# A change to a kernel

A Trainium2 kernel in Tile for eight cores. Each change is traced through the code before it is run; then its result is given, and at the end why.

## The inputs

From the reference program:

~~~python
kernel_name = 'mk_early_fusion_d1_tok_img768_r4_f15a4a'
~~~

The reference program's inputs, by name, type and shape, before any split over the cores:

~~~text
x: bfloat16 [64, 3, 224, 224]
txt: bfloat16 [64, 128, 192]
L0_tok_ln_gamma: bfloat16 [3840]
L0_tok_ln_beta: bfloat16 [3840]
L0_tok_W: bfloat16 [3840, 192]
L0_tok_b: bfloat16 [192]
L0_attn_norm_scale: bfloat16 [192]
L0_attn_norm_bias: bfloat16 [192]
L0_attn_W_attn: bfloat16 [192, 576]
L0_attn_b_attn: bfloat16 [576]
L0_attn_W_proj: bfloat16 [192, 192]
L0_attn_b_proj: bfloat16 [192]
L0_attn_sinks: bfloat16 [12]
L0_attn_rezero: bfloat16 [1]
L0_ffn_slots: bfloat16 [64, 192]
L0_ffn_scale: bfloat16 [64]
L0_ffn_fc1_weight: bfloat16 [64, 192, 768]
L0_ffn_fc1_bias: bfloat16 [64, 768]
L0_ffn_fc2_weight: bfloat16 [64, 768, 192]
L0_ffn_fc2_bias: bfloat16 [64, 192]
L0_ffn_norm_weight: bfloat16 [192]
~~~

## The kernel

This version passes the check below. Parts that the changes do not touch are left out, as marked.

~~~python
import numpy as np
import ml_dtypes
import concourse.bass as bass
import concourse.tile as tile
from concourse import mybir
from concourse.libnrt import PhysicalAddress, get_dma_mask_from_physical, logical_to_physical_core_id
F32 = mybir.dt.float32
BF = mybir.dt.bfloat16
AF = mybir.ActivationFunctionType
OP = mybir.AluOpType
AX = mybir.AxisListType
GROUPS = [list(range(8))]
ALL = ("core_a", "core_b", "hbm")
T = 324
NB = 8
HB = 4
LMAX = 1e37
EPS = 1e-5
Q = 128
TP = 384
SHIFT = 112.0 * float(np.log(2.0))
def input_shard_spec():
    return {
        "x": (ALL, None, None, None),
        "txt": (ALL, None, None),
        "L0_ffn_fc1_weight": (ALL, None, None),
        "L0_ffn_fc1_bias": (ALL, None),
        "L0_ffn_fc2_weight": (ALL, None, None),
        "L0_ffn_fc2_bias": (ALL, None),
    }
def _consts():
# ... lines 32 to 73 left out
    tab = np.tile(np.concatenate([c, s], 0), (4, 1)).astype(np.float32)
# ... lines 75 to 79 left out
def kernel(tc, ins, outs):
    nc = tc.nc
    out = outs[0]
    ins = {k: v[tuple(slice(None) for _ in v.shape)] for k, v in ins.items()}
    pe, ve, sc, gp, sy = nc.tensor, nc.vector, nc.scalar, nc.gpsimd, nc.sync
# ... lines 85 to 91 left out
    with pers as P1, wk as W:
        sc.preload_act_table_set("natural_log_exp_and_others")
        P0 = p0.__enter__()
        PS = ps.__enter__()
        def pm(shape, dt=F32, tag="m"):
            return PS.tile(shape, dt, name=tag, tag=tag)
        x = ins["x"]
        wr = P0.tile([128, 2, 15, 192], BF, name="wr")
        gam = P1.tile([128, 2, 15], BF, name="gam")
        bet = P1.tile([128, 2, 15], BF, name="bet")
        cb = P1.tile([128, cb_np.shape[1]], BF, name="cbt")
        xr = P0.tile([112, 3, 16, 224], BF, name="xr")
        tb = P0.tile([112, 2, 3, 224], BF, name="tb")
        gp.memset(tb[:], 0.0)
        sy.dma_start(out=gam[:], in_=ins["L0_tok_ln_gamma"].rearrange("(f p k) -> p f k", f=2, k=15))
# ... lines 107 to 112 left out
        sy.dma_start(out=cb[:], in_=cb_d[:, :])
        sc.dma_start(out=tb[1:112, 0], in_=xr[0:111, :, 15, :])
        sc.dma_start(out=tb[0:111, 1], in_=xr[1:112, :, 0, :])
        eye = cb[:, 0:128]
        S1, S2, S3, S3X, S4, S4X, DUP = [cb[:, 128 * i:128 * (i + 1)] for i in range(1, 8)]
        ZL, ZR = cb[:, 1024:1208], cb[:, 1208:1392]
        ZT, ZB = cb[:, 1392:1568], cb[:, 1568:1744]
        SEL, IROW, ZERO, wcnt = cb[:, 1744:1872], cb[:, 1872:2076], cb[:, 2076:2204], cb[:, 2204:2212]
        tabh = P1.tile([128, T + 10], F32, name="tabt")
        sy.dma_start(out=tabh[:], in_=tab_d[:, :])
        tab = tabh[:, 0:T]
        sy.dma_start(out=bet[:], in_=ins["L0_tok_ln_beta"].rearrange("(f p k) -> p f k", f=2, k=15))
        tokb = P1.tile([1, 192], BF, name="tokb")
        sy.dma_start(out=tokb[:], in_=ins["L0_tok_b"].unsqueeze(0))
        txa = P1.tile([128, NB, 194], BF, name="txa")
        gp.memset(txa[:], 0.0)
        txb = P0.tile([68, NB, 192], BF, name="txb")
        sc.dma_start(out=txa[0:60, :, 0:192], in_=ins["txt"][:, 0:60, :].rearrange("b t d -> t b d"))
        sc.dma_start(out=txb[:], in_=ins["txt"][:, 60:128, :].rearrange("b t d -> t b d"))
        wa1 = P0.tile([128, 576], BF, name="wa1")
        wa2 = P0.tile([128, 576], BF, name="wa2")
        gp.memset(wa2[:], 0.0)
        sy.dma_start(out=wa1[:], in_=ins["L0_attn_W_attn"][0:128, :])
        sy.dma_start(out=wa2[64:128, :], in_=ins["L0_attn_W_attn"][128:192, :])
        sy.dma_start(out=wa2[0:1, :], in_=ins["L0_attn_b_attn"].unsqueeze(0))
        col = P1.tile([128, 4], BF, name="col")
        gp.memset(col[:], 0.0)
        gp.memset(col[0:1, 3:4], 1.0)
        for j, k in ((0, "L0_attn_norm_scale"), (2, "L0_attn_norm_bias")):
            v = ins[k].unsqueeze(1)
            sc.dma_start(out=col[:, j:j + 1], in_=v[0:128, :])
            sc.dma_start(out=col[64:128, j + 1:j + 2], in_=v[128:192, :])
        wp1r = P0.tile([128, 192], BF, name="wp1r")
        wp2r = P0.tile([128, 192], BF, name="wp2r")
        bpr = P0.tile([128, 192], BF, name="bpr")
        gp.memset(wp2r[0:64], 0.0)
        sy.dma_start(out=wp1r[:], in_=ins["L0_attn_W_proj"][0:128, :])
        sy.dma_start(out=wp2r[64:128, :], in_=ins["L0_attn_W_proj"][128:192, :])
        sy.dma_start(out=bpr[:], in_=ins["L0_attn_b_proj"].unsqueeze(0).broadcast_to((128, 192)))
        rz = P1.tile([128, 1], BF, name="rz")
        sc.dma_start(out=rz[:], in_=ins["L0_attn_rezero"].unsqueeze(0).broadcast_to((128, 1)))
        slr = P0.tile([64, 192], BF, name="slr")
        sc.dma_start(out=slr[:], in_=ins["L0_ffn_slots"][:, :])
        ssc = P1.tile([64, 1], BF, name="ssc")
        sc.dma_start(out=ssc[:], in_=ins["L0_ffn_scale"].unsqueeze(1))
        nwb = P1.tile([128, 192], BF, name="nwb")
        sy.dma_start(out=nwb[:], in_=ins["L0_ffn_norm_weight"].unsqueeze(0).broadcast_to((128, 192)))
        snk = P1.tile([128, 12], BF, name="snk")
        sy.dma_start(out=snk[:], in_=ins["L0_attn_sinks"].unsqueeze(0).broadcast_to((128, 12)))
        gw = P0.tile([128, 30, 192], BF, name="gw")
        ve.tensor_tensor(out=gw[:, :, 0:192], in0=wr[:].rearrange("p f k d -> p (f k) d"),
                         in1=gam[:].rearrange("p f k -> p (f k)").unsqueeze(2).broadcast_to((128, 30, 192)), op=OP.mult)
        ones = P1.tile([128, 128], BF, name="ones")
        gp.memset(ones[:], 1.0)
        onesf = P1.tile([1, 128], F32, name="onesf")
        gp.memset(onesf[:], 1.0)
        cm = pm([128, 192])
        for i in range(30):
            pe.matmul(cm[:], lhsT=ones[:], rhs=gw[:, i, :], start=(i == 0), stop=(i == 29))
        cmn = P1.tile([128, 192], F32, name="cmn")
        ve.tensor_scalar(out=cmn[:], in0=cm[:], scalar1=-1.0 / 3840, scalar2=None, op0=OP.mult)
# ... lines 174 to 177 left out
        brs = P1.tile([1, 192], F32, name="brs")
        ve.tensor_tensor(out=brs[:], in0=br[:], in1=tokb[:], op=OP.add)
        gp.memset(onesf[:, 68:128], 0.0)
        brow = P1.tile([Q, 2, 192], F32, name="brow")
        for i in range(2):
            brb = pm([Q, 192])
            pe.matmul(brb[:], lhsT=(onesf[:, 0:1].broadcast_to((1, Q)) if i == 0 else onesf[:, 0:Q]), rhs=brs[:], start=True, stop=True)
            ve.tensor_copy(out=brow[:, i, :], in_=brb[:])
        weff = P1.tile([128, 8, 194], BF, name="weff")
        gp.memset(weff[:], 0.0)
        gp.tensor_copy(out=weff[:, :, 192], in_=wcnt)
        def g_(f, k):
            return gw[:, f * 15 + k, :]
        def fin_w(psw, g, n):
            ve.scalar_tensor_tensor(out=weff[:n, g, 0:192], in0=cmn[:n, 0:192], scalar=tabh[:n, T + 2 + g:T + 3 + g],
                                    in1=psw[:n, 0:192], op0=OP.mult, op1=OP.add)
        for f in range(2):
            for c in range(3):
                psw = pm([128, 192])
                mats = [(eye, f, c), (S1, f, 3 + c), (S2, f, 6 + c), (S3, f, 9 + c), (S4, f, 12 + c)]
                mats.append((S3X, 1, 9 + c) if f == 0 else (S4X, 0, 12 + c))
                for i, (m, ff, k) in enumerate(mats):
                    pe.matmul(psw[:], lhsT=m, rhs=g_(ff, k), start=(i == 0), stop=(i == 5))
                fin_w(psw, c * 2 + f, 128)
        for g in (6, 7):
            psw = pm([128, 192])
            if g == 6:
                mats = [(ZL[:, 88 - o:184 - o], f, 3 + c) for c in range(3) for f in range(2) for o in (c * 16 + f * 8,)]
                mats += [(ZR[:, 88 - o:184 - o], f, 6 + c) for c in range(3) for f in range(2) for o in (48 + c * 16 + f * 8,)]
            else:
                mats = [(ZT[:, 80 - o:176 - o], 0, 9 + c) for c in range(3) for o in (c * 16,)]
                mats += [(ZB[:, 80 - o:176 - o], 1, 12 + c) for c in range(3) for o in (48 + c * 16,)]
# ... lines 210 to 212 left out
        XT = P1.tile([128, 8, NB, 196], BF, name="XT")
        psq = PS.tile([128, 16], F32, name="y", tag="y", bufs=1)
        rows = xr[:].rearrange("p c r w -> p (c r) w")
        for g in range(8):
            n = 128 if g < 6 else 96
            xg = P0.tile([112, 14, 128], BF, name="xg", bufs=3)
# ... lines 219 to 232 left out
            tp = [PS.tile([128, 1024], BF, name="s", tag="s", bufs=4) for j in range(2)]
            for w in range(14):
                pe.transpose(tp[w // 7][:n, (w % 7) * 112:(w % 7) * 112 + 112], xg[:, w, 0:n], eye[:112, :112])
            xq = P0.tile([128, NB, 196], BF, name="xq", bufs=2)
# ... lines 237 to 245 left out
        ssq = P1.tile([128, 16], F32, name="ssq")
        ve.memset(ssq[:], 1.0 - EPS)
        ve.tensor_scalar(out=ssq[:, 0:16:2], in0=psq[:, 0:16:2], scalar1=1.0 / 3840, scalar2=None, op0=OP.mult)
        ve.tensor_scalar(out=ssq[:68, 1:16:2], in0=psq[:68, 1:16:2], scalar1=1.0 / 3840, scalar2=None, op0=OP.mult)
        nscol = P1.tile([128, 2], F32, name="nscol")
        ve.tensor_copy(out=nscol[:], in_=col[:, 0:2])
        wsc = []
        wraw = []
        for ci, (wa, kn, kr) in enumerate(((wa1, 128, 128), (wa2, 128, 128))):
            raw = P0.tile([kr, 24, 32], BF, name="raw%d" % ci)
# ... lines 256 to 259 left out
            s = P1.tile([128, 24 * 32], BF, name="ws%d" % ci)
# ... lines 261 to 265 left out
        qkb = P1.tile([128, 6], F32, name="qkb")
# ... lines 267 to 270 left out
        ve.tensor_scalar(out=qkb[:, 0:3], in0=pb[:, 0:3], scalar1=0.25, scalar2=None, op0=OP.mult)
        ve.tensor_copy(out=qkb[:, 3:6], in_=pb[:, 3:6])
        wv1 = P1.tile([128, 192], BF, name="wv1")
        wv2 = P1.tile([128, 192], BF, name="wv2")
        gp.tensor_scalar(out=wv1[:], in0=wa1[:, 384:576], scalar1=nscol[:, 0:1], scalar2=None, op0=OP.mult)
        gp.tensor_scalar(out=wv2[:], in0=wa2[:, 384:576], scalar1=nscol[:, 1:2], scalar2=None, op0=OP.mult)
# ... lines 277 to 279 left out
        bv = P1.tile([128, 192], F32, name="bv")
        ve.tensor_copy(out=bv[:], in_=pv[:])
        rzf = P1.tile([128, 1], F32, name="rzf")
        ve.tensor_copy(out=rzf[:], in_=rz[:])
        wp1 = P1.tile([128, 192], BF, name="wp1")
        wp2 = P1.tile([128, 192], BF, name="wp2")
        bpb = P1.tile([128, 192], F32, name="bpb")
        gp.tensor_scalar(out=bpb[:], in0=bpr[:], scalar1=rzf[:, 0:1], scalar2=None, op0=OP.mult)
        gp.tensor_scalar(out=wp1[:], in0=wp1r[:], scalar1=rzf[:, 0:1], scalar2=None, op0=OP.mult)
        gp.tensor_scalar(out=wp2[:], in0=wp2r[:], scalar1=rzf[:, 0:1], scalar2=None, op0=OP.mult)
        ngc = P1.tile([128, 12], F32, name="ngc")
        ve.tensor_scalar(out=ngc[:], in0=snk[:], scalar1=-1.0, scalar2=-SHIFT, op0=OP.mult, op1=OP.add)
        sst = P1.tile([64, 4], F32, name="sst")
        sq = P0.tile([64, 192], F32, name="sqs")
        sc.activation(out=sq[:], in_=slr[:], func=AF.Square, accum_out=sst[:, 0:1])
        ve.tensor_scalar(out=sst[:, 1:2], in0=sst[:, 0:1], scalar1=1e-10, scalar2=None, op0=OP.max)
        sc.activation(out=sst[:, 2:3], in_=sst[:, 1:2], func=AF.Ln)
        sc.activation(out=sst[:, 3:4], in_=sst[:, 2:3], func=AF.Exp, scale=-0.5)
        ve.tensor_tensor(out=sst[:, 0:1], in0=sst[:, 3:4], in1=ssc[:], op=OP.mult)
        sln = P0.tile([64, 192], BF, name="sln")
        ve.tensor_scalar(out=sln[:], in0=slr[:], scalar1=sst[:, 0:1], scalar2=None, op0=OP.mult)
# ... lines 301 to 303 left out
        slT = P1.tile([128, 2, 128], BF, name="slT")
        gp.memset(slT[:], 0.0)
        ve.tensor_copy(out=slT[:, 0, 0:64], in_=slp[:, 0:64])
        ve.tensor_copy(out=slT[64:128, 1, 0:64], in_=slp[64:128, 64:128])
        h2 = P1.tile([Q, NB, 3, 192], F32, name="h2")
        gp.memset(h2[:, :, 2, :], 0.0)
        gp.tensor_copy(out=h2[0:68, :, 2, :], in_=txb[:])
# ... lines 311 to 313 left out
        f1a = P2.tile([128, 8, 768], BF, name="f1a")
        f1b = P2.tile([65, 8, 768], BF, name="f1b")
        f2 = P2.tile([128, 8, 6, 192], BF, name="f2")
        b2 = P2.tile([32, 8, 192], BF, name="b2")
        sy.dma_start(out=f1a[:], in_=ins["L0_ffn_fc1_weight"][:, 0:128, :].rearrange("s i o -> i s o"))
        sy.dma_start(out=f1b[0:64], in_=ins["L0_ffn_fc1_weight"][:, 128:192, :].rearrange("s i o -> i s o"))
        sy.dma_start(out=f1b[64:65], in_=ins["L0_ffn_fc1_bias"].unsqueeze(0))
        sy.dma_start(out=f2[:], in_=ins["L0_ffn_fc2_weight"].rearrange("s (p k) d -> p s k d", p=128))
        sy.dma_start(out=b2[:], in_=ins["L0_ffn_fc2_bias"].unsqueeze(0).broadcast_to((32, 8, 192)))
        NZ = 2
        Vt = [P1.tile([Q, 3, 12, 17], BF, name="Vt%d" % i) for i in range(NZ)]
        KRt = [[P1.tile([Q, TP], BF, name="KR%d_%d" % (i, g)) for g in range(3)] for i in range(NZ)]
        PAt = [P1.tile([Q, 4, TP], BF, name="PA%d" % i) for i in range(2)]
        PBt = [P1.tile([Q, 4, T], BF, name="PB%d" % i) for i in range(2)]
        Edt = [P1.tile([Q, TP], BF, name="Ed%d" % i) for i in range(2)]
# ... lines 329 to 336 left out
        yin = [P1.tile([64, HB, 192], BF, name="yin%d" % i) for i in range(2)]
        EcT = P1.tile([64, NB, TP], BF, name="EcT")
        rcs = P1.tile([Q, NB, 3], F32, name="rcs")
        Lall = P1.tile([Q, NB, 3, 12], F32, name="Lall")
        live = {}
        def rsqrt_ln(dst, src, tmp):
            sc.activation(out=tmp, in_=src, func=AF.Ln)
            sc.activation(out=dst, in_=tmp, func=AF.Exp, scale=-0.5)
        def tpose(tp, src, c):
            for i in range(3):
                pe.transpose(tp[:, c * TP + i * Q:c * TP + (i + 1) * Q], src[:, i, c * 64:c * 64 + 128], eye)
        def tevac(eng, tp, c, nm):
            d = W.tile([128, TP], BF, name=nm, bufs=2)
            (sc.copy if eng is sc else eng.tensor_copy)(out=d[:], in_=tp[:, c * TP:(c + 1) * TP])
            return d
        def embed(b, qt="qa", qn=6, zt="z", zn=2):
            pt = pm([Q, 2, 256])
            st = W.tile([Q, 2, 8], F32, name="st")
            mv = W.tile([Q, 3, 8], F32, name="mv")
            bs = W.tile([Q, 3, 6], F32, name="bs")
            for i in range(2):
# ... lines 358 to 360 left out
                for g in range(8):
                    n = 128 if g < 6 else 96
                    pe.matmul(pt[:tn, i, 0:193], lhsT=XT[:n, g, b, t0:t0 + tn], rhs=weff[:n, g, 0:193],
                              start=(g == 0 and i == 0), stop=(g == 7 and i == 0), skip_group_check=True)
# ... lines 365 to 368 left out
                yield
            ve.bn_stats(out=bs[:, 2, :], in_=h2[:, b, 2, :])
            ve.bn_aggr(out=mv[:, 2, 0:2], in_=bs[:, 2, :])
            ve.tensor_scalar(out=st[:, :, 0], in0=pt[:, :, 192], scalar1=1.0 / 3840, scalar2=None, op0=OP.mult)
            ve.tensor_tensor(out=st[:, :, 2], in0=st[:, :, 0], in1=st[:, :, 0], op=OP.mult)
            ve.scalar_tensor_tensor(out=st[:, :, 3], in0=ssq[:Q, 2 * b:2 * b + 2], scalar=EPS, in1=st[:, :, 2], op0=OP.add, op1=OP.subtract)
            yield
            sc.activation(out=st[:, :, 4], in_=st[:, :, 3], func=AF.Ln)
            sc.activation(out=st[:, :, 5], in_=st[:, :, 4], func=AF.Exp, scale=-0.5)
            yield
            for i in range(2):
                ve.scalar_tensor_tensor(out=h2[:, b, i, :], in0=pt[:, i, 0:192], scalar=st[:, i, 5:6],
                                        in1=brow[:, i, :], op0=OP.mult, op1=OP.add)
            yield
            for i in range(2):
                ve.bn_stats(out=bs[:, i, :], in_=h2[:, b, i, :])
            for i in range(2):
                ve.bn_aggr(out=mv[:, i, 0:2], in_=bs[:, i, :])
            ve.tensor_scalar(out=mv[:, :, 2], in0=mv[:, :, 1], scalar1=EPS, scalar2=None, op0=OP.add)
            yield
            sc.activation(out=mv[:, :, 3], in_=mv[:, :, 2], func=AF.Ln)
            sc.activation(out=mv[:, :, 4], in_=mv[:, :, 3], func=AF.Exp, scale=-0.5)
            yield
            z = W.tile([Q, 3, 192], BF, name=zt, bufs=zn)
            for i in range(3):
                ve.tensor_scalar(out=z[:, i, :], in0=h2[:, b, i, :], scalar1=mv[:, i, 0:1], scalar2=mv[:, i, 4:5],
                                                     op0=OP.subtract, op1=OP.mult)
            yield
            tp = pm([128, 1024], BF)
# ... lines 398 to 404 left out
            QA, KR, V = [], KRt[b % NZ], Vt[b % NZ]
            live[b] = (QA, KR, V)
            ps_ = {}
            def hb(i):
                gp.tensor_tensor(out=h2[:, b, i], in0=h2[:, b, i], in1=bpb[:], op=OP.add)
            def qk(n):
                p = pm([128, T])
                o = n[0] * 384 + n[1] * 128
                pe.matmul(p[:], lhsT=wsc[0][:, o:o + 128], rhs=z1[:, 0:T], start=True, stop=False)
                pe.matmul(p[:], lhsT=wsc[1][:, o:o + 128], rhs=z2[:, 0:T], start=False, stop=True)
                ps_[n] = p
            def rope(n):
                t = W.tile([128, T], BF, name=qt if n[0] == 0 else "ka", bufs=qn if n[0] == 0 else 3)
                ve.scalar_tensor_tensor(out=t[:], in0=ps_.pop(n)[:], scalar=qkb[:, n[0] * 3 + n[1]:n[0] * 3 + n[1] + 1], in1=tab, op0=OP.add, op1=OP.mult)
                if n[0] == 0:
                    QA.append(t)
                else:
                    ps_["ka", n[1]] = t
            def dup(g):
                p = pm([128, T])
                pe.matmul(p[:], lhsT=DUP, rhs=ps_.pop(("ka", g))[:], start=True, stop=True)
                ps_["pd"] = p
            def kr(g):
                sc.copy(out=KR[g][:, 0:T], in_=ps_.pop("pd")[:])
            def vm(i):
                p = pm([Q, 192])
                pe.matmul(p[:], lhsT=z1[:, i * Q:(i + 1) * Q], rhs=wv1[:], start=True, stop=False)
                pe.matmul(p[:], lhsT=z2[:, i * Q:(i + 1) * Q], rhs=wv2[:], start=False, stop=True)
                ps_["v"] = p
            def vev(i):
                ve.tensor_tensor(out=V[:, i, :, 0:16], in0=ps_.pop("v")[:].rearrange("p (h i) -> p h i", i=16),
                                 in1=bv[:].rearrange("p (h i) -> p h i", i=16), op=OP.add)
# ... lines 437 to 441 left out
            for g in range(3):
# ... lines 443 to 456 left out
                if g < 2:
                    qk((1, g + 1))
                else:
                    vm(1)
                yield
# ... lines 462 to 466 left out
        def post(b):
# ... lines 468 to 476 left out
            bs2 = W.tile([Q, 3, 6], F32, name="bs2")
            ms = W.tile([Q, 8, 3], F32, name="ms")
            pp = None
            for i in range(4):
                if i:
                    ve.tensor_tensor(out=h2[:, b, i - 1, :], in0=pp[:], in1=h2[:, b, i - 1, :], op=OP.add)
                if i < 3:
                    pp = pm([Q, 192])
# ... lines 485 to 489 left out
            for i in range(3):
                ve.bn_aggr(out=ms[:, 0:2, i], in_=bs2[:, i, :])
            u = W.tile([Q, 3, 192], F32, name="u")
            uq = W.tile([Q, 192], BF, name="uq")
            yield
            for i in range(3):
                ve.scalar_tensor_tensor(out=u[:, i, :], in0=h2[:, b, i, :], scalar=ms[:, 0, i:i + 1], in1=nwb[:Q], op0=OP.subtract, op1=OP.mult)
            ve.tensor_scalar(out=ms[:, 2, :], in0=ms[:, 1, :], scalar1=1.0 + EPS, scalar2=EPS * EPS, op0=OP.mult, op1=OP.add)
            yield
            for i in range(3):
                sc.activation(out=uq[:], in_=u[:, i, :], func=AF.Square, accum_out=ms[:, 3, i:i + 1])
            yield
            ve.tensor_scalar(out=ms[:, 3, :], in0=ms[:, 3, :], scalar1=1e-30, scalar2=None, op0=OP.max)
            sc.activation(out=ms[:, 4:6, :], in_=ms[:, 2:4, :], func=AF.Ln)
            yield
            ve.tensor_tensor(out=ms[:, 6, :], in0=ms[:, 5, :], in1=ms[:, 4, :], op=OP.subtract)
            ve.tensor_scalar(out=ms[:, 6, :], in0=ms[:, 6, :], scalar1=float(np.log(1e-10)), scalar2=None, op0=OP.max)
            ve.tensor_tensor(out=ms[:, 7, :], in0=ms[:, 6, :], in1=ms[:, 4, :], op=OP.add)
            sc.activation(out=ms[:, 4, :], in_=ms[:, 7, :], func=AF.Exp, scale=-0.5)
            sc.activation(out=ms[:, 5, :], in_=ms[:, 6, :], func=AF.Exp, scale=0.5)
            yield
            tk = W.tile([Q, 3, 192], BF, name="tk")
            for i in range(3):
                ve.tensor_scalar(out=tk[:, i, :], in0=u[:, i, :], scalar1=ms[:, 4, i:i + 1], scalar2=None, op0=OP.mult)
            yield
            tp = pm([128, 1024], BF)
            tpose(tp, tk, 0)
            yield
            tpose(tp, tk, 1)
            tT1 = tevac(sc, tp, 0, "tT1")
            yield
# ... lines 521 to 526 left out
            dm = W.tile([Q, 4], F32, name="dm")
            ve.tensor_reduce(out=dm[:, 0:1], in_=ld[:], axis=AX.X, op=OP.max, negate=True)
            yield
            Ed = Edt[b % 2]
            sc.activation(out=Ed[:, 0:T], in_=ld[:], func=AF.Exp, bias=dm[:, 0:1], accum_out=dm[:, 1:2])
            lc = pm([Q, 3, 64])
            for i in range(3):
# ... lines 534 to 536 left out
            cmx = W.tile([Q, 3], F32, name="cmx")
            Ec = W.tile([Q, 3, 64], BF, name="Ec")
            ve.tensor_reduce(out=cmx[:], in_=lc[:], axis=AX.X, op=OP.max, negate=True)
            ve.reciprocal(out=dm[:, 2:3], in_=dm[:, 1:2])
            yield
            for i in range(3):
                sc.activation(out=Ec[:, i, :], in_=lc[:, i, :], func=AF.Exp, bias=cmx[:, i:i + 1], accum_out=rcs[:, b, i:i + 1])
            tpd = pm([128, 1024], BF)
            for i in range(3):
                pe.transpose(tpd[:, i * Q:(i + 1) * Q], Ed[:, i * Q:(i + 1) * Q], eye)
            yield
            DT = W.tile([Q, 3, 64], BF, name="DT")
            ve.tensor_tensor(out=DT[:], in0=tpd[:, 0:TP].rearrange("p (i s) -> p i s", i=3)[:, :, 0:64],
                             in1=ms[:, 5, :].unsqueeze(2).broadcast_to((Q, 3, 64)), op=OP.mult)
            for i in range(3):
                pe.transpose(tpd[:64, TP + i * Q:TP + (i + 1) * Q], Ec[:, i, :], eye)
            yield
            sc.copy(out=EcT[:, b, :], in_=tpd[:64, TP:2 * TP])
            py2 = pm([64, 192])
            for i in range(3):
                pe.matmul(py2[:], lhsT=DT[:, i, :], rhs=tk[:, i, :], start=(i == 0), stop=(i == 2))
            yield
            ve.tensor_scalar(out=yin[b // HB][:, b % HB, :], in0=py2[:], scalar1=dm[:64, 2:3], scalar2=None, op0=OP.mult)
            yield
        y1 = P2.tile([128, 8, 32], BF, name="y1")
        y2 = P2.tile([65, 8, 32], BF, name="y2")
        gp.memset(y2[64:65], 1.0)
        yall = [P2.tile([32, 8, 192], BF, name="yall")] * 2
        yout = [P2.tile([32, 8, 192], BF, name="yout%d" % i) for i in range(2)]
        yret = [P2.tile([64, HB, 192], BF, name="yret%d" % i) for i in range(2)]
        OT = [[P2.tile([(Q, Q, 68)[i], HB, 192], BF, name="OT%d_%d" % (hf, i)) for i in range(3)] for hf in range(2)]
        every = [nc.dram_tensor("every%d" % hf, (8, HB, T, 192), BF)[:, :, :, :] for hf in range(2)]
        hpre = P2.tile([128, 8, 6, 32], F32, name="hpre")
        hT = P2.tile([128, 8, 6, 32], BF, name="hT")
        def a2a(dst, src, pat):
            with tc.collective(replica_groups=GROUPS, shared_outs=[dst[:]], sems=1) as cc:
                cc.remote_dma_broadcast_einops(dst[:], src[:], remote_sem=cc.sems[0], rearrange=pat)
                cc.wait_inc(cc.sems[0], 16, acquire=[dst[:]])
        def experts(hf):
            a2a(yall[hf], yin[hf], "R (S s) b d -> S (R b) s d")
            yield
            tp = pm([128, 2, 8, 32], BF)
            for s in range(8):
                pe.transpose(tp[:, 0, s, :], yall[hf][:, s, 0:128], eye[:32, :32])
            for s in range(8):
                pe.transpose(tp[:64, 1, s, :], yall[hf][:, s, 128:192], eye[:32, :32])
            yield
            ve.tensor_copy(out=y1[:], in_=tp[:, 0])
            ve.tensor_copy(out=y2[0:64], in_=tp[:64, 1])
            yield
            ph = None
            for s in range(0, 10, 2):
                if s:
                    ve.tensor_copy(out=hpre[:, s - 2:s], in_=ph[:])
                if s < 8:
                    ph = pm([128, 2, 6, 32])
                    for j in range(2):
                        for k in range(6):
                            pe.matmul(ph[:, j, k, :], lhsT=f1a[:, s + j, k:768:6], rhs=y1[:, s + j, :], start=True, stop=False)
                            pe.matmul(ph[:, j, k, :], lhsT=f1b[:, s + j, k:768:6], rhs=y2[:, s + j, :], start=False, stop=True)
                        yield
            sc.activation(out=hT[:].rearrange("p s k t -> p (s k t)"), in_=hpre[:].rearrange("p s k t -> p (s k t)"), func=AF.Gelu)
            sc.preload_act_table_set("natural_log_exp_and_others")
            yield
            yield
            po = None
            for s in range(0, 10, 2):
                if s:
                    ve.tensor_tensor(out=yout[hf][:, s - 2:s, :], in0=po[:], in1=b2[:, s - 2:s, :], op=OP.add)
                if s < 8:
                    po = pm([32, 2, 192])
                    for j in range(2):
                        for k in range(6):
                            pe.matmul(po[:, j, :], lhsT=hT[:, s + j, k, :], rhs=f2[:, s + j, k, :], start=(k == 0), stop=(k == 5))
                        yield
            yield
            ve.reciprocal(out=rcs[:, hf * HB:hf * HB + HB], in_=rcs[:, hf * HB:hf * HB + HB])
            a2a(yret[hf], yout[hf], "R (S b) s d -> S (R s) b d")
            yield
            yield
            pc = None
            prev = None
            for i in range(3):
                tn = (Q, Q, 68)[i]
                for c in range(HB):
                    b = hf * HB + c
                    if prev:
                        prev()
                    pc = pm([Q, 192])
                    pe.matmul(pc[:], lhsT=EcT[:, b, i * Q:(i + 1) * Q], rhs=yret[hf][:, c, :], start=True, stop=True)
                    def prev(pc=pc, b=b, i=i, c=c, tn=tn):
                        ve.scalar_tensor_tensor(out=OT[hf][i][:, c, :], in0=pc[:tn], scalar=rcs[:tn, b, i:i + 1],
                                                in1=h2[:tn, b, i, :], op0=OP.mult, op1=OP.add)
                    yield
            prev()
            yield
        def parts(d, hf):
            return [(d[:, i * Q:min(T, i * Q + Q), :].rearrange("b p d -> p b d"), OT[hf][i]) for i in range(3)]
        def emit(hf):
            ev = every[hf]
            with tc.collective(replica_groups=GROUPS, shared_outs=[ev[:]], sems=1, stream="o%d" % hf) as cc:
                for arm in tc.SwitchCoreId([mybir.EngineType.Pool]):
                    me = arm.logical % 8
                    root = logical_to_physical_core_id(arm.logical - me, arm.node_id_4, trn_type="TRN2")
                    pa = PhysicalAddress.from_phys(root, node_id=arm.node_id_4)
                    if me:
                        for d, o in parts(ev[me], hf):
                            cc.remote_dma(d, o[:], remote_sem=cc.sems[0],
                                          pid=pa.pnc, routing_id=pa.rid, dma_engine_mask=get_dma_mask_from_physical(arm.pa.phys, root))
                    else:
                        for d, o in parts(out[hf * HB:hf * HB + HB], hf):
                            gp.dma_start(out=d, in_=o[:])
                        cc.wait_entry_barrier(synchronizes=[ev[:]])
                        n = 3 * sum(bin(get_dma_mask_from_physical(
                            logical_to_physical_core_id(arm.logical + k, arm.node_id_4, trn_type="TRN2"), root)).count("1") for k in range(1, 8))
                        cc.wait_inc(cc.sems[0], n, acquire=[ev[:]])
                        gp.dma_start(out=out[:].rearrange("(r h b) t d -> r h (b t d)", h=2, b=HB)[1:8, hf].rearrange("r (p f) -> r p f", p=128),
                                     in_=ev[1:8].rearrange("r b t d -> r (b t d)").rearrange("r (p f) -> r p f", p=128))
        def exact(b):
            QA, KR, V = live.pop(b)
            y = W.tile([Q, 3, 192], BF, name="yx", bufs=1)
            gp.memset(y[:, 2, :], 0.0)
            for i in range(3):
                qn, kw = (Q, Q, 68)[i], min(T, (i + 1) * Q)
                for h in range(12):
                    g, q = h // 4, slice((h % 4) * 32, (h % 4) * 32 + 32)
                    S = PS.tile([Q, 512], F32, name="s", tag="s", bufs=4)
                    pe.matmul(S[:qn, 0:kw], lhsT=QA[g][q, i * Q:i * Q + qn], rhs=KR[g][q, 0:kw], start=True, stop=True)
                    SS = W.tile([Q, 3, 192], F32, name="u")[:].rearrange("p a d -> p (a d)")
                    sc.copy(out=SS[:qn, 0:kw], in_=S[:qn, 0:kw])
                    gp.affine_select(out=SS[:qn, i * Q:kw], in_=SS[:qn, i * Q:kw], pattern=[[-1, kw - i * Q]],
                                     compare_op=OP.is_ge, fill=-1e30, base=0, channel_multiplier=1)
                    m = W.tile([Q, 8], F32, name="mx")
                    ve.tensor_reduce(out=m[:qn, 0:1], in_=SS[:qn, 0:kw], axis=AX.X, op=OP.max)
                    ve.tensor_tensor(out=m[:qn, 1:2], in0=m[:qn, 0:1], in1=snk[:qn, h:h + 1], op=OP.max)
                    ve.tensor_scalar(out=m[:qn, 2:3], in0=m[:qn, 1:2], scalar1=-1.0, scalar2=None, op0=OP.mult)
                    Pn = W.tile([128, TP], BF, name="tT1", bufs=2)
                    sc.activation(out=Pn[:qn, 0:kw], in_=SS[:qn, 0:kw], func=AF.Exp, bias=m[:qn, 2:3], accum_out=m[:qn, 3:4])
                    sc.activation(out=m[:qn, 4:5], in_=snk[:qn, h:h + 1], func=AF.Exp, bias=m[:qn, 2:3])
                    ve.tensor_tensor(out=m[:qn, 5:6], in0=m[:qn, 3:4], in1=m[:qn, 4:5], op=OP.add)
                    ve.reciprocal(out=m[:qn, 6:7], in_=m[:qn, 5:6])
                    PT = W.tile([128, TP], BF, name="tT2", bufs=2)
                    for k in range(i + 1):
                        kn = min(Q, kw - k * Q)
                        tp = pm([128, 1024], BF)
                        pe.transpose(tp[:kn, 0:qn], Pn[:qn, k * Q:k * Q + kn], eye[:qn, :qn])
                        ve.tensor_copy(out=PT[:kn, k * Q:k * Q + qn], in_=tp[:kn, 0:qn])
                    yo = pm([Q, 16])
                    for k in range(i + 1):
                        kn = min(Q, kw - k * Q)
                        pe.matmul(yo[:qn, :], lhsT=PT[:kn, k * Q:k * Q + qn], rhs=V[:kn, k, h, 0:16], start=(k == 0), stop=(k == i))
                    ve.tensor_scalar(out=y[:qn, i, h * 16:h * 16 + 16], in0=yo[:qn, :], scalar1=m[:qn, 6:7], scalar2=None, op0=OP.mult)
            yy[b] = y
        def guard(hf):
            ok = W.tile([Q, 3, 192], F32, name="u")[:].rearrange("p a d -> p (a d)")[:, 0:HB * 36]
            okr = W.tile([Q, 1], BF, name="okr", bufs=1)
            oki = W.tile([1, 1], mybir.dt.int32, name="oki", bufs=1)
            ve.tensor_scalar(out=ok, in0=Lall[:, hf * HB:hf * HB + HB].rearrange("p b i h -> p (b i h)"),
                             scalar1=LMAX, scalar2=None, op0=OP.is_le)
            ve.tensor_reduce(out=okr[:], in_=ok, axis=AX.X, op=OP.min)
            p = pm([1, 1])
            pe.matmul(p[:], lhsT=okr[:], rhs=ones[:, 0:1], start=True, stop=True)
            ve.tensor_copy(out=oki[:], in_=p[:])
            n_ok = nc.values_load(oki[0:1, 0:1], min_val=0, max_val=128, skip_runtime_bounds_check_because="a count of 128 partitions")
            with tc.If(n_ok < 128):
                keep = dict(live)
                for b in list(range(hf * HB, hf * HB + HB)) + sorted(live):
                    xt = W.tile([68, 192], BF, name="xt", bufs=1)
                    gp.dma_start(out=xt[:], in_=ins["txt"][b, 60:128, :])
                    gp.memset(h2[:, b, 2, :], 0.0)
                    gp.tensor_copy(out=h2[0:68, b, 2, :], in_=xt[:])
                    for _ in embed(b, "qx", 3, "zx", 1):
                        pass
                    if b in keep:
                        continue
                    exact(b)
                    for _ in post(b):
                        pass
                live.clear()
                live.update(keep)
        NE, NP, NX, SL = 26, 24, 37, 30
        yy = {}
        plan = {}
        def put(gen, lo, hi, n):
            for j in range(n):
                plan.setdefault(lo + j * (hi - lo) // n, []).append(gen)
        def fill(n):
            for gen in plan.pop(n, []):
                next(gen)
        pend = []
        def scores(b, g, hf):
            QA, KR, V = live[b]
            Ss = [PS.tile([Q, 512], F32, name="s", tag="s", bufs=4) for r in range(4)]
            for lo, k in (((0, 0),) if hf == 0 else ((0, 1), (196, 2))):
                for r in range(4):
                    q = slice(r * 32, r * 32 + 32)
                    pe.matmul(Ss[r][:, lo:lo + T - k * Q], lhsT=KR[g][q, k * Q:(k + 1) * Q], rhs=QA[g][q, k * Q:T], start=True, stop=True)
            return Ss
        def pvs(p, r):
            b, g, hf, PT = p
            V = Vt[b % NZ]
            if hf == 0 and r == 0:
                py = PS.tile([Q, 204], F32, name="y", tag="y", bufs=1)
# ... lines 740 to 742 left out
            pe.matmul(yy["p2"][:], lhsT=ZERO, rhs=cb[:, 0:204], start=False, stop=False, skip_group_check=True)
            pyv = yy["py"]
            for k in ((0,) if hf == 0 else (1, 2)):
                for i in range(k, 3):
                    lh = (PT[:, r, i * Q:(i + 1) * Q] if k == 0 else
                          PT[:, r, (i - 1) * Q:i * Q] if k == 1 else PT[:, r, 196:T])
                    pe.matmul(pyv[:, i, r, :], lhsT=lh, rhs=V[:, k, g * 4 + r, :], start=False, stop=(k == i), skip_group_check=True)
            if hf == 1 and r == 3:
                if g == 0:
                    yy[b] = W.tile([Q, 3, 192], BF, name="yy")
                y = yy[b]
                ve.tensor_copy(out=Lall[:, b, :, g * 4:g * 4 + 4], in_=pyv[:, :, :, 16])
                rl = W.tile([Q, 3, 4], F32, name="rl")
                ve.reciprocal(out=rl[:], in_=Lall[:, b, :, g * 4:g * 4 + 4])
                ve.tensor_tensor(out=y[:, :, g * 64:(g + 1) * 64].rearrange("p i (h e) -> p i h e", e=16), in0=pyv[:, :, :, 0:16],
                                 in1=rl[:].unsqueeze(3).broadcast_to((Q, 3, 4, 16)), op=OP.mult)
        ET = mybir.EngineType
        with tc.manual_schedule(engines={ET.PE, ET.Activation, ET.DVE, ET.Pool}):
            es = [embed(b) for b in range(NB)]
            xs = experts(0)
            for j in range(18):
                next(es[0])
                if 3 <= j < 13:
                    next(es[1])
            put(es[0], 0, 5, NE - 18)
            for b in range(1, NB):
                if b > 1:
                    put(es[b], (b - 2) * SL, (b - 2) * SL + 9, 7)
                    put(es[b], (b - 2) * SL + 9, (b - 1) * SL, 3)
                put(es[b], (b - 1) * SL + 8, b * SL - 1, NE - 10)
            for b in range(NB - 1):
                put(post(b), (b + 1) * SL + 6, (b + 2) * SL + (0 if b in (HB - 1, NB - 2) else 6), NP)
            put(xs, (HB + 1) * SL + 4, (HB + 4) * SL - 4, NX)
            for b in range(NB):
                if b == HB + 1:
                    prev = pend.pop()
                    for r in range(4):
                        pvs(prev, r)
                    guard(0)
                sl = b * SL
                for g in range(3):
                    for hf in range(2):
# ... lines 785 to 787 left out
                        PT = (PAt, PBt)[hf][(b * 3 + g) % 2]
                        n = T if hf == 0 else 264
                        prev = pend.pop() if pend else None
                        for r in range(4):
                            sc.activation(out=PT[:, r, 0:n], in_=Ss[r][:, 0:n], func=AF.Exp, bias=ngc[:, g * 4 + r:g * 4 + r + 1])
                            if r % 2:
                                for o, w in (((0, Q),) if hf == 0 else ((0, Q), (196, 68))):
                                    gp.affine_select(out=PT[:, r - 1:r + 1, o:o + w], in_=PT[:, r - 1:r + 1, o:o + w], pattern=[[0, 2], [1, w]],
                                                     compare_op=OP.is_ge, fill=0.0, base=0, channel_multiplier=-1)
# ... lines 797 to 801 left out
                live.pop(b)
            assert not plan
            prev = pend.pop()
            for r in range(4):
                pvs(prev, r)
            emit(0)
            for _ in post(NB - 1):
                pass
            guard(1)
            n = sum(1 for _ in experts(1))
            assert n == NX, n
            emit(1)
        p2.__exit__(None, None, None)
        ps.__exit__(None, None, None)
~~~

## The check

Each version is built for the chip and then run in the instruction-level simulator with its race detector on. The run must end, and the outputs must be finite and agree with the reference within bounds. A version can fail by a data race, a semaphore race, a deadlock, NaN or inf, wrong values, a read of memory that it has not written, or a refusal by the build. The simulator fills memory that was never written with NaN and refuses most reads of bytes that still belong to an earlier tile. Tile gives a tile its slot at its first write; tiles of one tag take their slots in the order in which the code first writes them, while other ready work may be reordered; a deadlock over slots is found when the kernel is built.

## Change 1, to the kernel above

~~~diff
--- before.py
+++ after.py
@@ -164,6 +164,9 @@
                          in1=gam[:].rearrange("p f k -> p (f k)").unsqueeze(2).broadcast_to((128, 30, 192)), op=OP.mult)
         ones = P1.tile([128, 128], BF, name="ones")
         gp.memset(ones[:], 1.0)
+        hlf = P1.tile([128, 2], F32, name="hlf")
+        gp.memset(hlf[:, 0:1], -0.5)
+        gp.memset(hlf[:, 1:2], 0.5)
         onesf = P1.tile([1, 128], F32, name="onesf")
         gp.memset(onesf[:], 1.0)
         cm = pm([128, 192])
@@ -372,9 +375,7 @@
             ve.tensor_scalar(out=st[:, :, 0], in0=pt[:, :, 192], scalar1=1.0 / 3840, scalar2=None, op0=OP.mult)
             ve.tensor_tensor(out=st[:, :, 2], in0=st[:, :, 0], in1=st[:, :, 0], op=OP.mult)
             ve.scalar_tensor_tensor(out=st[:, :, 3], in0=ssq[:Q, 2 * b:2 * b + 2], scalar=EPS, in1=st[:, :, 2], op0=OP.add, op1=OP.subtract)
-            yield
-            sc.activation(out=st[:, :, 4], in_=st[:, :, 3], func=AF.Ln)
-            sc.activation(out=st[:, :, 5], in_=st[:, :, 4], func=AF.Exp, scale=-0.5)
+            gp.tensor_tensor(out=st[:, :, 5], in0=st[:, :, 3], in1=hlf[:, 0:1].broadcast_to((Q, 2)), op=OP.pow)
             yield
             for i in range(2):
                 ve.scalar_tensor_tensor(out=h2[:, b, i, :], in0=pt[:, i, 0:192], scalar=st[:, i, 5:6],
@@ -385,9 +386,7 @@
             for i in range(2):
                 ve.bn_aggr(out=mv[:, i, 0:2], in_=bs[:, i, :])
             ve.tensor_scalar(out=mv[:, :, 2], in0=mv[:, :, 1], scalar1=EPS, scalar2=None, op0=OP.add)
-            yield
-            sc.activation(out=mv[:, :, 3], in_=mv[:, :, 2], func=AF.Ln)
-            sc.activation(out=mv[:, :, 4], in_=mv[:, :, 3], func=AF.Exp, scale=-0.5)
+            gp.tensor_tensor(out=mv[:, :, 4], in0=mv[:, :, 2], in1=hlf[:, 0:1].broadcast_to((Q, 3)), op=OP.pow)
             yield
             z = W.tile([Q, 3, 192], BF, name=zt, bufs=zn)
             for i in range(3):
@@ -499,18 +498,15 @@
             for i in range(3):
                 sc.activation(out=uq[:], in_=u[:, i, :], func=AF.Square, accum_out=ms[:, 3, i:i + 1])
             yield
-            ve.tensor_scalar(out=ms[:, 3, :], in0=ms[:, 3, :], scalar1=1e-30, scalar2=None, op0=OP.max)
-            sc.activation(out=ms[:, 4:6, :], in_=ms[:, 2:4, :], func=AF.Ln)
-            yield
-            ve.tensor_tensor(out=ms[:, 6, :], in0=ms[:, 5, :], in1=ms[:, 4, :], op=OP.subtract)
-            ve.tensor_scalar(out=ms[:, 6, :], in0=ms[:, 6, :], scalar1=float(np.log(1e-10)), scalar2=None, op0=OP.max)
-            ve.tensor_tensor(out=ms[:, 7, :], in0=ms[:, 6, :], in1=ms[:, 4, :], op=OP.add)
-            sc.activation(out=ms[:, 4, :], in_=ms[:, 7, :], func=AF.Exp, scale=-0.5)
-            sc.activation(out=ms[:, 5, :], in_=ms[:, 6, :], func=AF.Exp, scale=0.5)
+            ve.scalar_tensor_tensor(out=ms[:, 3, :], in0=ms[:, 2, :], scalar=1e-10, in1=ms[:, 3, :], op0=OP.mult, op1=OP.max)
+            gp.tensor_tensor(out=ms[:, 4:6, :], in0=ms[:, 2:4, :], in1=hlf[:, 0:1].unsqueeze(2).broadcast_to((Q, 2, 3)), op=OP.pow)
+            yield
+            ve.tensor_tensor(out=ms[:, 6, :], in0=ms[:, 3, :], in1=ms[:, 5, :], op=OP.mult)
+            ve.tensor_tensor(out=ms[:, 6, :], in0=ms[:, 6, :], in1=ms[:, 4, :], op=OP.mult)
             yield
             tk = W.tile([Q, 3, 192], BF, name="tk")
             for i in range(3):
-                ve.tensor_scalar(out=tk[:, i, :], in0=u[:, i, :], scalar1=ms[:, 4, i:i + 1], scalar2=None, op0=OP.mult)
+                ve.tensor_scalar(out=tk[:, i, :], in0=u[:, i, :], scalar1=ms[:, 5, i:i + 1], scalar2=None, op0=OP.mult)
             yield
             tp = pm([128, 1024], BF)
             tpose(tp, tk, 0)
@@ -547,7 +543,7 @@
             yield
             DT = W.tile([Q, 3, 64], BF, name="DT")
             ve.tensor_tensor(out=DT[:], in0=tpd[:, 0:TP].rearrange("p (i s) -> p i s", i=3)[:, :, 0:64],
-                             in1=ms[:, 5, :].unsqueeze(2).broadcast_to((Q, 3, 64)), op=OP.mult)
+                             in1=ms[:, 6, :].unsqueeze(2).broadcast_to((Q, 3, 64)), op=OP.mult)
             for i in range(3):
                 pe.transpose(tpd[:64, TP + i * Q:TP + (i + 1) * Q], Ec[:, i, :], eye)
             yield
@@ -630,28 +626,44 @@
                     yield
             prev()
             yield
-        def parts(d, hf):
-            return [(d[:, i * Q:min(T, i * Q + Q), :].rearrange("b p d -> p b d"), OT[hf][i]) for i in range(3)]
-        def emit(hf):
+        def part(d, i):
+            return d[:, i * Q:min(T, i * Q + Q), :].rearrange("b p d -> p b d")
+        def root_of(arm, k=0):
+            return logical_to_physical_core_id(arm.logical - arm.logical % 8 + k, arm.node_id_4, trn_type="TRN2")
+        def flush(hf, i=None):
+            t = slice(0, T) if i is None else slice(i * Q, min(T, i * Q + Q))
+            o = out[:].rearrange("(r h b) t d -> r h b t d", h=2, b=HB)[1:8, hf]
+            if i is None:
+                gp.dma_start(out=o.rearrange("r b t d -> r (b t d)").rearrange("r (p f) -> r p f", p=128),
+                             in_=every[hf][1:8].rearrange("r b t d -> r (b t d)").rearrange("r (p f) -> r p f", p=128))
+            else:
+                gp.dma_start(out=o[:, :, t].rearrange("r b t d -> r b (t d)"), in_=every[hf][1:8, :, t].rearrange("r b t d -> r b (t d)"))
+        def flush_root(hf):
+            for arm in tc.SwitchCoreId([mybir.EngineType.Pool]):
+                if arm.logical % 8 == 0:
+                    flush(hf)
+        def emit(hf, steps=None):
             ev = every[hf]
-            with tc.collective(replica_groups=GROUPS, shared_outs=[ev[:]], sems=1, stream="o%d" % hf) as cc:
-                for arm in tc.SwitchCoreId([mybir.EngineType.Pool]):
-                    me = arm.logical % 8
-                    root = logical_to_physical_core_id(arm.logical - me, arm.node_id_4, trn_type="TRN2")
-                    pa = PhysicalAddress.from_phys(root, node_id=arm.node_id_4)
-                    if me:
-                        for d, o in parts(ev[me], hf):
-                            cc.remote_dma(d, o[:], remote_sem=cc.sems[0],
-                                          pid=pa.pnc, routing_id=pa.rid, dma_engine_mask=get_dma_mask_from_physical(arm.pa.phys, root))
-                    else:
-                        for d, o in parts(out[hf * HB:hf * HB + HB], hf):
-                            gp.dma_start(out=d, in_=o[:])
-                        cc.wait_entry_barrier(synchronizes=[ev[:]])
-                        n = 3 * sum(bin(get_dma_mask_from_physical(
-                            logical_to_physical_core_id(arm.logical + k, arm.node_id_4, trn_type="TRN2"), root)).count("1") for k in range(1, 8))
-                        cc.wait_inc(cc.sems[0], n, acquire=[ev[:]])
-                        gp.dma_start(out=out[:].rearrange("(r h b) t d -> r h (b t d)", h=2, b=HB)[1:8, hf].rearrange("r (p f) -> r p f", p=128),
-                                     in_=ev[1:8].rearrange("r b t d -> r (b t d)").rearrange("r (p f) -> r p f", p=128))
+            with tc.collective(replica_groups=GROUPS, shared_outs=[ev[:]], sems=3, stream="o%d" % hf) as cc:
+                for i in range(3):
+                    if steps:
+                        for _ in range((5, 4, 4)[i]):
+                            next(steps)
+                    for arm in tc.SwitchCoreId([mybir.EngineType.Pool]):
+                        me = arm.logical % 8
+                        pa = PhysicalAddress.from_phys(root_of(arm), node_id=arm.node_id_4)
+                        if me:
+                            cc.remote_dma(part(ev[me], i), OT[hf][i][:], remote_sem=cc.sems[i], pid=pa.pnc, routing_id=pa.rid,
+                                          dma_engine_mask=get_dma_mask_from_physical(arm.pa.phys, root_of(arm)))
+                        else:
+                            gp.dma_start(out=part(out[hf * HB:hf * HB + HB], i), in_=OT[hf][i][:])
+                            if i == 2:
+                                cc.wait_entry_barrier(synchronizes=[ev[:]])
+                                n = sum(bin(get_dma_mask_from_physical(root_of(arm, k), root_of(arm))).count("1") for k in range(1, 8))
+                                for k in range(3):
+                                    cc.wait_inc(cc.sems[k], n, acquire=[ev[1:8, :, k * Q:min(T, k * Q + Q)]])
+                                    if hf:
+                                        flush(hf, k)
         def exact(b):
             QA, KR, V = live.pop(b)
             y = W.tile([Q, 3, 192], BF, name="yx", bufs=1)
@@ -702,7 +714,7 @@
                 keep = dict(live)
                 for b in list(range(hf * HB, hf * HB + HB)) + sorted(live):
                     xt = W.tile([68, 192], BF, name="xt", bufs=1)
-                    gp.dma_start(out=xt[:], in_=ins["txt"][b, 60:128, :])
+                    sy.dma_start(out=xt[:], in_=ins["txt"][b, 60:128, :])
                     gp.memset(h2[:, b, 2, :], 0.0)
                     gp.tensor_copy(out=h2[0:68, b, 2, :], in_=xt[:])
                     for _ in embed(b, "qx", 3, "zx", 1):
@@ -714,7 +726,7 @@
                         pass
                 live.clear()
                 live.update(keep)
-        NE, NP, NX, SL = 26, 24, 37, 30
+        NE, NP, NX, SL = 24, 23, 37, 30
         yy = {}
         plan = {}
         def put(gen, lo, hi, n):
@@ -751,25 +763,25 @@
                 if g == 0:
                     yy[b] = W.tile([Q, 3, 192], BF, name="yy")
                 y = yy[b]
+                rl = W.tile([Q, 3, 4], F32, name="rl")
+                ve.reciprocal(out=rl[:], in_=pyv[:, :, :, 16])
                 ve.tensor_copy(out=Lall[:, b, :, g * 4:g * 4 + 4], in_=pyv[:, :, :, 16])
-                rl = W.tile([Q, 3, 4], F32, name="rl")
-                ve.reciprocal(out=rl[:], in_=Lall[:, b, :, g * 4:g * 4 + 4])
                 ve.tensor_tensor(out=y[:, :, g * 64:(g + 1) * 64].rearrange("p i (h e) -> p i h e", e=16), in0=pyv[:, :, :, 0:16],
                                  in1=rl[:].unsqueeze(3).broadcast_to((Q, 3, 4, 16)), op=OP.mult)
         ET = mybir.EngineType
         with tc.manual_schedule(engines={ET.PE, ET.Activation, ET.DVE, ET.Pool}):
             es = [embed(b) for b in range(NB)]
             xs = experts(0)
-            for j in range(18):
+            for j in range(16):
                 next(es[0])
-                if 3 <= j < 13:
+                if 3 <= j < 11:
                     next(es[1])
-            put(es[0], 0, 5, NE - 18)
+            put(es[0], 0, 5, NE - 16)
             for b in range(1, NB):
                 if b > 1:
-                    put(es[b], (b - 2) * SL, (b - 2) * SL + 9, 7)
-                    put(es[b], (b - 2) * SL + 9, (b - 1) * SL, 3)
-                put(es[b], (b - 1) * SL + 8, b * SL - 1, NE - 10)
+                    put(es[b], (b - 2) * SL, (b - 2) * SL + 9, 6)
+                    put(es[b], (b - 2) * SL + 9, (b - 1) * SL, 2)
+                put(es[b], (b - 1) * SL + 8, b * SL - 1, NE - 8)
             for b in range(NB - 1):
                 put(post(b), (b + 1) * SL + 6, (b + 2) * SL + (0 if b in (HB - 1, NB - 2) else 6), NP)
             put(xs, (HB + 1) * SL + 4, (HB + 4) * SL - 4, NX)
@@ -808,8 +820,11 @@
             for _ in post(NB - 1):
                 pass
             guard(1)
-            n = sum(1 for _ in experts(1))
-            assert n == NX, n
-            emit(1)
+            x1 = experts(1)
+            next(x1)
+            flush_root(0)
+            for _ in range(NX - 14):
+                next(x1)
+            emit(1, x1)
         p2.__exit__(None, None, None)
         ps.__exit__(None, None, None)
~~~

### Trace

1. Inventory, in diff order.
- `hlf`: P1 tile [128,2] F32, written by two `gp.memset` calls.
- `embed`, first hunk: one `yield` and the Ln/Exp pair go, and `gp.tensor_tensor ... OP.pow` writes `st[:, :, 5]`.
- `embed`, second hunk: the same for `mv[:, :, 4]`.
- `post`: Ln/Exp replaced by pow on `ms` rows 4:6. Row 6 becomes the ratio, `tk` takes row 5 and `DT` takes row 6.
- `parts`/`emit` become `part`, `root_of`, `flush`, `flush_root` and `emit(hf, steps)` with `sems=3`.
- `guard`: the `xt` load moves to `sy`.
- `NE, NP, NX, SL` go from 26, 24, 37, 30 to 24, 23, 37, 30.
- `pvs`: the reciprocal reads PSUM directly.
- Prologue and `put` counts of `es` change.
- The tail steps `x1` and passes it to `emit`.

2. Is the pow operand written and legal? `gp.memset(hlf[:, 0:1], -0.5)` fills all 128 partitions before any `embed`. `st`, `mv`, `ms` and `hlf` are W or P1 tiles in SBUF, so GpSimd touches no PSUM. The shapes are (Q,2), (Q,3) and (Q,2,3), each matched by the broadcast. Column 1 of `hlf` is written and not read. The growth is 8 bytes per partition before padding.

3. Does pow give the same numbers in `embed`? Before: exp(-0.5 ln v). Now: v^-0.5, with v in `st[:, :, 3]`, or `mv[:, :, 2]` carrying `+EPS`. The padded rows of the second tile take `ssq` = 1-EPS plus EPS, minus mean squared; what the `pt` padding holds depends partly on left-out lines. For any v that Ln accepted, pow agrees.

4. Does the algebra in `post` hold? Old: row 7 = ln max(ss, 1e-10·v), row 4 = its inverse root, row 5 = sqrt(max(ss/v, 1e-10)). New: row 3 = max(1e-10·v, ss), row 5 = row3^-0.5, row 4 = v^-0.5, row 6 = row3·row5·row4 = sqrt(row3/v). `tk` reads row 5 and `DT` reads row 6, so both meanings survive. For a constant row, v = EPS² = 1e-10, row 3 = 1e-20, row 5 = 1e10 and row 6 = 1e-5: finite, and equal to the old floor. Part of `post` is left out, so any further use of row 4 there is not visible.

5. Do the step counts match the generators? For `embed`, each hunk removes one `yield` and adds none, so 26 becomes 24. es[0]: 16 + (NE-16) = 16+8 = 24. es[1]: j = 3..10 gives 8, plus NE-8 = 16, total 24. es[2] to es[7]: 6+2+16 = 24. These agree.

6. `post` needs the same count. Removed between the Square loop's `yield` and the `yield` before `tk`: one `yield`, after `func=AF.Ln`. Added in that stretch: one `yield`, after the `OP.pow` line. The other `post` hunk only changes `ms[:, 5, :]` to `ms[:, 6, :]`. The number of yields is unchanged, while NP drops from 24 to 23.

7. Is 24 really the number of yields, given that some lines are left out? `fill` calls `next(gen)` bare. With fewer than 24 yields, the passing version's 24th call would raise StopIteration during the build. With 25 or more, 24 calls would stop no later than the `yield` after the `py2` matmuls, and the `yin` write would be missing there for b = 0..6. The final printed lines are: matmuls into `py2`, `yield`, `ve.tensor_scalar(out=yin[b // HB][:, b % HB, :], in0=py2[:], ...)`, `yield`. A passing kernel therefore has exactly 24, the last being the trailing one. The left-out lines do not change, so the new version also has 24.

8. Run `put` with 23. For b=0, lo=36, hi=66: calls j = 0..22 land in slots 36..64. Call 23 returns at the `yield` after the `py2` matmuls, and no 24th call exists. The `tensor_scalar` into `yin[0][:, 0, :]` is never traced. For b=3, lo=126 and hi=150, the last call is in slot 126+22·24//23 = 148, with the same stop. For b=6 it is also the same. Only b=7 is complete, because `for _ in post(NB - 1)` drains it. `assert not plan` does not notice, since every planned call was made.

9. Does anything else write `yin[0]`? `guard(0)` traces `for _ in post(b)` for b = 0..3, but under `with tc.If(n_ok < 128)`. That arm is taken only if some `Lall` exceeds LMAX = 1e37 or is NaN. On the ordinary path `n_ok` is 128 and the arm is skipped. Tile still sees a writer, so the printed code gives no plain cause for a build refusal. No memset of `yin` is printed.

10. Who reads it? `experts(0)` begins with `a2a(yall[hf], yin[hf], ...)`. Its first `next` is at (HB+1)·30+4 = 154, and it sends all of `yin[0]`, 64×4×192 elements. None of those bytes was written on the main path. The source is NaN fill, read by `remote_dma_broadcast_einops`; if let through, it would go via `yall` and the expert matmuls into the outputs. For hf=1, `yin[1]` columns 0..2 (b = 4..6) are unwritten too.

11. Does the new `emit` step `x1` correctly? The yields of `experts` are 3 + 8 + 2 + 8 + 1 + 2 + 12 + 1 = 37. The tail does 1 + (37-14) = 24 calls, stopping before the combine loop. Then 5 calls reach i=1, c=0, whose `prev()` finishes `OT[1][0]`. Four more reach i=2, c=0 and finish `OT[1][1]`. Four more run the last `prev()`. The total is 37, and each send follows its producers in the code.

12. Are the semaphores sound? Each `cc.sems[i]` receives one transfer from each of 7 senders, and the wait value sums the mask bits over k = 1..7. The old factor of 3 is replaced by three semaphores. `flush(hf, k)` reads `every[1][1:8, :, t]` after `wait_inc` with that same range acquired. For hf=0, `flush_root(0)` follows a collective whose three waits were all issued. The core's own rows of `out` and the flushed rows (r = 1..7) are disjoint.

13. Remaining places. `pvs`: `rl` reads `pyv[:, :, :, 16]` on VectorE with a single PSUM input, and `Lall` copies the same values for the guard. `guard`: `xt` is loaded by `sy` and read by `gp.tensor_copy`, a dependency on the tile. Both close.

14. Weighing. The missing last step of `post(b)` for b = 0..6 holds on every schedule, and it is met at the first exchange, before any output exists. The expected report is a read of `yin[0]` that nothing wrote. If the copy were let through, the same bytes would show as NaN later, which is the second choice. The new remote sends and pow operands raise no earlier fault.

Verdict before the run: it reads memory that it has not written, or goes out of bounds (chance of passing: 4 in 100).

### Result

The version read memory that it had not written, or went out of bounds.

~~~text
concourse.bass_interp.WorkerFailure: Worker process crashed during simulation: 1 (exit code 1), 3 (exit code 1), 4 (exit code 1), 5 (exit code 1), 6 (exit code 1), 7 (exit code 1), 8 (exit code 1)
Worker 1 raised RuntimeError: Attempt to read data for sbuf tensor yin0_757 (id: 90) accessed memory that's uninitialized
(The other workers' errors are in this exception's `raised`, and on stderr.)
~~~

## Trying a fix

Steps 6 to 10 found this fault: `yin0_757` on worker 1 is `yin[0]`, sent by `experts(0)` before its writer is traced. `NP` must equal the 24 steps of `post`. Correcting that count mends `yin[1]` too and leaves every new instruction in place.

~~~diff
--- before.py
+++ after.py
@@ -727,5 +727,5 @@
                 live.clear()
                 live.update(keep)
-        NE, NP, NX, SL = 24, 23, 37, 30
+        NE, NP, NX, SL = 24, 24, 37, 30
         yy = {}
         plan = {}
~~~

Each planned `post(b)` now makes its 24th call. For b = 3 it falls in slot 149, before `experts(0)` starts at 154; for b = 6 it falls in slot 239, the last one. The remaining risk is a slot deadlock from the shifted order, or a fault in the split sends, the flushes or the `pow` operands that the early read hid. The slots of `post` are those of the passing version, which weighs for a pass. Chance of passing: 87 in 100.

The patched version passed the check.

The run confirms that the count of 24 closes the unwritten read; the patched version was not run on a chip. The patch cures the fault and gives up only the lower `NP`. The try's "before its writer is traced" is wrong: the scheduled generators never traced that write at all.

## Why change 1 failed

A generator driven by bare `next` calls emits only the code up to the `yield` that its last call reaches, so the planned count has to match its yields. The rule comes from `put` and `fill`; before the change the two agreed. On a chip (not run) the exchange would send whatever bytes SBUF holds there, so seven of the eight batches would feed the experts wrong data.

The trace in hindsight. The forecast was right, and by the true cause; steps 6 to 10 decided it. Recounted: `es` totals 24, `experts` has 37 yields and the tail makes 24 + 13 calls. In step 8, "is never traced" holds for the scheduled generator only, since step 9 names the copy that `guard(0)` traces under `tc.If`. Step 7 inferred the 24 yields across left-out lines from the passing kernel's behaviour; the message and the one-number repair bear it out. The doubts left in steps 3 and 4 on padding and on row 4 of `ms` are settled for the simulator by the patched version; the one in step 9 on a build refusal is settled by the failing run, which reached the simulator.

To carry over. When a change removes or adds `yield` in a generator driven by a fixed number of `next` calls, or alters that number, recount the yields removed and added, compare with the constant, and see which statement lies behind the last one reached.
